# A change to a kernel

A Trainium2 kernel in raw Bass. Each change is traced through the code before it is run; then its result is given, and at the end why.

## The inputs

From the reference program:

~~~python
kernel_name = 'mk_seq_postln_d1_jaxref_r8_e10f01'
~~~

The reference program's inputs, by name, type and shape:

~~~text
L0_attn_x: float32 [8, 512, 128]
L0_attn_Wq: float32 [128, 128]
L0_attn_bq: float32 [128]
L0_attn_Wk: float32 [128, 128]
L0_attn_bk: float32 [128]
L0_attn_Wv: float32 [128, 128]
L0_attn_bv: float32 [128]
L0_attn_Wo: float32 [128, 128]
L0_attn_bo: float32 [128]
L0_attn_phase_modulators: float32 [16, 16]
L0_attn_interference_weights: float32 [16]
L0_ffn_index_b: int32 [256]
L0_ffn_index_t: int32 [256]
L0_ffn_sw1: float32 [64, 128]
L0_ffn_sb1: float32 [64]
L0_ffn_sw2: float32 [64, 128]
L0_ffn_sb2: float32 [64]
L0_ffn_sw3: float32 [128, 64]
L0_ffn_sb3: float32 [128]
L0_ffn_s_ln_g: float32 [64]
L0_ffn_s_ln_b: float32 [64]
L0_ffn_sg_w: float32 [1, 128]
L0_ffn_sg_b: float32 [1]
L0_ffn_eg_w: float32 [8, 128]
L0_ffn_eg_b: float32 [8]
L0_ffn_exp_bias: float32 [8]
L0_ffn_ew1: float32 [8, 64, 128]
L0_ffn_eb1: float32 [8, 64]
L0_ffn_ew2: float32 [8, 64, 128]
L0_ffn_eb2: float32 [8, 64]
L0_ffn_ew3: float32 [8, 128, 64]
L0_ffn_eb3: float32 [8, 128]
L0_ffn_sel_ln_g: float32 [64]
L0_ffn_sel_ln_b: float32 [64]
~~~

## The kernel

This version passes the check below. Parts that the changes do not touch are left out, as marked.

~~~python
from contextlib import ExitStack
import numpy as np
import concourse.bass as bass
from concourse import mybir
ALU = mybir.AluOpType
ACT = mybir.ActivationFunctionType
AX = mybir.AxisListType
F32 = mybir.dt.float32
F32R = mybir.dt.float32r
I32 = mybir.dt.int32
I16 = mybir.dt.int16
BF16 = mybir.dt.bfloat16
P = 128
B, S, E = 8, 512, 128
H, D = 16, 8
W = 16
HID = 64
EXPERTS = 8
M = 256
NB = 4
NG = B // NB
T = S // P
GT = NB * T
NT = B * T
UNITS = NG * H
L = 32
# ... lines 27 to 31 left out
NEWTON_STEPS = 3
SLOTS = 3
# ... lines 34 to 59 stand in the diff
def steps_of(u, usual, last):
    return last if u == UNITS - 1 else usual
# ... lines 62 to 66 left out
A = D + 1
VPAD = (SLOTS - 1) * A
LOOP_TILES, LOOP_CHUNKS = 2, GT // 2
TAIL_TILES, TAIL_CHUNKS = 4, GT // 4
HALF = TAIL_CHUNKS // 2
KERR = 2.7e-18 * 1e6
COS_ONE = 2.0 ** -12 / KERR * 0.99
B_LINKS = 5
# ... lines 75 to 84 stand in the diff
            return ctx.enter_context(nc.sbuf_tensor(name, shape, dt))
        def sem(name):
            return ctx.enter_context(nc.semaphore(name))
        x_group = sb("x_group", [P, NB * S])
        comb = sb("comb", [P, NT, E])
        s_t = sb("s_t", [P, 2, T * NB * S])
        x_rows = s_t[:, 1, 0:NT * E].rearrange("p (j e) -> p j e", e=E)
        probs = sb("probs", [P, 2, T * NB * S])
# ... lines 93 to 99 left out
        v_pad = sb("v_pad", [P, 2, GT, A + 2 * VPAD])
        r_z = sb("r_z", [P, GT * SLOTS])
        x_y = sb("x_y", [P, X_COLS])
        x_p = sb("x_p", [P, X_COLS])
# ... lines 104 to 110 stand in the diff
        w_head = sb("w_head", [P, 2, 3, L])
        b_head = sb("b_head", [P, 2, 3])
        c2 = sb("c2", [P, W, H])
        c2_head = sb("c2_head", [P, 1, W])
        iw = sb("iw", [P, W])
        half_pi = sb("half_pi", [P, 1])
# ... lines 117 to 119 left out
        sw12_t = sb("sw12_t", [P, 2 * HID])
        sw3 = comb[:, NT - 3:NT - 1, :].rearrange("p a (c h) -> p a c h", h=HID)
        sw3_t = sb("sw3_t", [P, 2, P])
        rows = sb("rows", [P, 5, E])
        BO, SB12, SB3, LN_S, LN_X = range(5)
        class Chunk:
# ... lines 126 to 131 left out
            def part(self, t0, k):
                return Chunk(k, [b[:, t0:t0 + k, :] for b in self.buffers])
# ... lines 134 to 143 left out
        x_bo = x_group[:].rearrange("p (k e) -> p k e", e=E)
# ... lines 145 to 150 left out
        MT = M // P
        EC = EXPERTS * HID // P
# ... lines 153 to 158 left out
        tail = new_chunk(GT + 2 * MT, from_tail_memory)
        rest, moe = tail.part(0, GT), tail.part(GT, 2 * MT)
        ew = scratch(3 * EC * P).rearrange("p (i c d) -> p i c d", i=3, c=EC)
        ew_t = scratch((3 * EC + 1) * P).rearrange("p (c d) -> p c d", d=P)
        eb12 = scratch(2 * EXPERTS * HID).rearrange("p (i n) -> p i n", i=2)
        zx = scratch(MT * (EC + 1) * P).rearrange("p (j c n) -> p j c n", j=MT, c=EC + 1)
        G = 1 + EXPERTS
        gate_rows = scratch(P)
        gate_t = scratch(G)
# ... lines 168 to 171 left out
        gates = scratch(MT * G).rearrange("p (j g) -> p j g", j=MT)
        biased = scratch(MT * EXPERTS).rearrange("p (j g) -> p j g", j=MT)
        chosen = scratch(MT * EXPERTS).rearrange("p (j g) -> p j g", j=MT)
# ... lines 175 to 180 stand in the diff
        bound = probs[:, 1, 4 * W * H:]
# ... lines 182 to 193 left out
        psum = ctx.enter_context(nc.psum_tensor("psum", [P, 8, S], F32))
# ... lines 195 to 198 left out
        def products_of(v, wg):
            return psum[:, 7, :] if wg == NWG - 1 else o_ps[(v * (NWG - 1) + wg) % 2]
        names = ("x_loaded x2_loaded sw3_zeroed w_loaded ffw_loaded pm_loaded xg_loaded masks_zeroed b_loaded masks_ready xn_stored "
                 "i_loaded i_ready e_loaded e_zeroed ew_turned ew_ready gathered scattered m_pe m_dve m_act "
                 "x_squared b_step st_shared  r_ready r_max ones_ready w_summed bound_chain flag_ready "
                 "c_free c_staged c_proj c_qkv c_vturned c_v c_scores c_angle c_cos c_max c_exp c_sum c_turned "
# ... lines 205 to 211 stand in the diff
        x_dram = a["L0_attn_x"].rearrange("b (t p) e -> p (b t) e", p=P)
        out_dram = a["out"].rearrange("b (t p) e -> p (b t) e", p=P)
        x1_dram = a["x1"].rearrange("(j p) e -> p j e", p=P)
        def on_all(ap, n):
            return ap.rearrange("(o n) -> o n", o=1).broadcast_to([P, n])
# ... lines 217 to 223 stand in the diff
        class Linked:
            def __init__(self, dve, chain, base):
# ... lines 226 to 231 left out
        C_TILE = W * C_WAVE
        C_UNIT = T * C_TILE
# ... lines 234 to 332 left out
        def _(sp):
# ... lines 334 to 360 left out
                sp.dma_start(loop_chunk.xr, x_dram[:, tile, :]).then_inc(s["xr_loaded"], 16)
                sp.wait_ge(s["x1_ready"], k + 1)
                sp.dma_start(x1_dram[:, tile, :], loop_chunk.x1).then_inc(s["x1_stored"], 16)
                sp.wait_ge(s["y2_ready"], k + 2)
                sp.dma_start(out_dram[:, tile, :], loop_chunk.y).then_inc(s["out_stored"], 16)
            tile = slice(GT - LOOP_TILES, GT)
            sp.dma_start(loop_chunk.xr, x_dram[:, tile, :]).then_inc(s["xr_loaded"], 16)
# ... lines 368 to 374 left out
            sp.dma_start(x1_dram[:, tile, :], loop_chunk.x1).then_inc(s["x1_stored"], 16)
# ... lines 376 to 387 left out
            sp.dma_start(out_dram[:, tile, :], loop_chunk.y).then_inc(s["out_stored"], 16)
            for ready, act_ready, dram, src, stored in (("x1_ready", "x1_act", x1_dram, rest.x1, "x1_stored"),
# ... lines 390 to 394 left out
                sp.dma_start(dram[:, GT + n:NT, :], src[:, n:GT, :]).then_inc(s[stored], 16)
            sp.wait_ge(s["x1_stored"], ALL_STORED)
            sp.wait_ge(s["out_stored"], ALL_STORED)
        @block.gpsimd
        def _(pool):
# ... lines 400 to 405 stand in the diff
                                    pattern=[[-1, P]], channel_multiplier=1).then_inc(s["masks_ready"], 1)
            def stage(n, p, done=s["staged"]):
# ... lines 408 to 412 left out
            def rstd_pool(k, norm):
                ch, n, base = loop_chunk, k * NORMS + norm + 1, (k * NORMS + norm) * 4
# ... lines 415 to 426 left out
                pool.wait_ge(s["rstd_chain"], base + 3)
                nc.gpsimd.tensor_tensor(var, var, t, ALU.add).then_inc(s["rstd_chain"], 1)
                pool.wait_ge(s["rstd_chain"], base + 4)
                nc.gpsimd.tensor_tensor(y, var, minus_half[:], ALU.pow).then_inc(s["rstd_ready"], 1)
            def add_rows(ch, k, loaded):
# ... lines 432 to 444 stand in the diff
            stage(0, 0)
# ... lines 446 to 449 left out
            with pool.If(fast == 1):
                def pair_of_units(g, i, last=False):
                    for half in range(2):
# ... lines 453 to 455 left out
                        if g == 1 and half == 0:
                            k = i - H // 2
                            pool.wait_ge(s["comb_done"], H)
                            pool.wait_ge(s["y2_ready"], k + 1)
                            nc.gpsimd.tensor_copy(comb_chunk, comb[:, bass.ds(k * LOOP_TILES, LOOP_TILES), :]) \
                                .then_inc(s["cs_ready"], 1)
# ... lines 462 to 469 stand in the diff
                with pool.Fori(0, H // 2) as i:
# ... lines 471 to 475 left out
            with pool.Else():
# ... lines 477 to 482 left out
                with pool.Fori(0, LOOP_CHUNKS) as k:
                    pool.wait_ge(s["c_free"], UNITS + 1)
                    pool.wait_ge(s["y2_ready"], k + 1)
                    nc.gpsimd.tensor_copy(comb_chunk, comb[:, bass.ds(k * LOOP_TILES, LOOP_TILES), :]) \
                        .then_inc(s["cs_ready"], 1)
                    add_rows(loop_chunk, k, k * 16 + 16)
                    rstd_pool(k, 0)
# ... lines 490 to 503 stand in the diff
                pool.indirect_dma_start(a["out"].rearrange("b t e -> (b t) e"), bass.IndirectOffsetOnAxis(index[:, 2, j:j + 1], 0),
                                        moe.y[:, j, :], None).then_inc(s["scattered"], 16)
            pool.wait_ge(s["scattered"], 16 * MT)
        @block.scalar
        def _(act):
# ... lines 509 to 531 left out
            scales = [act.alloc_register(f"scale{n}") for n in range(2)]
            with act.If(fast == 1):
                for g in range(NG):
                    with act.Fori(g * H // 2, (g + 1) * H // 2) as i:
                        for p in range(2):
                            u = i * 2 + p
                            act.wait_ge(s["st_copied"], u * T + T)
                            for w in range(WA):
                                act.reg_load(scales[(p + w) % 2], c2[0:1, w, bass.ds(u - g * H, 1)].bitcast(I32))
# ... lines 541 to 546 stand in the diff
                cos_act(act)
                with act.Fori(0, LOOP_CHUNKS) as k:
                    exp_of_h(loop_chunk, k)
            def copy_tile(stage, c, done, n=TAIL_TILES):
                ch, k, t0 = chunk_of(c)
                act.wait_ge(s[f"ff_pe{stage}"], k + 1)
                nc.scalar.activation(ch.tt[:, 0:n, :].rearrange("p k e -> p (k e)"), tail_bank(stage, c)[:, 0:n * E], ACT.Copy) \
                    .then_inc(s[done], 1)
            def scale_tiles(src, dst, chunks, done):
                for c in chunks:
                    for j in range(c * TAIL_TILES, (c + 1) * TAIL_TILES):
                        last = nc.scalar.activation(dst[:, j, :], src[:, j, :], ACT.Identity, bias=tail.shift[:, j, :],
                                                    scale=tail.rstd[:, j, :])
                    last.then_inc(s[done], 1)
# ... lines 561 to 563 left out
            act.wait_ge(s["ln_ready"], 1)
            scale_tiles(tail.y, tail.x1, range(HALF, TAIL_CHUNKS), "x1_act")
            for c in range(HALF, TAIL_CHUNKS):
                copy_tile(3, c, "tt_act")
            for c in range(TAIL_CHUNKS):
# ... lines 569 to 574 stand in the diff
            nc.scalar.activation(moe.e, moe.h[:, :, 0:HID], ACT.Sigmoid).then_inc(s["m_act"], 1)
# ... lines 576 to 627 stand in the diff
                return psum[:, 4:8, :] if first and j % 2 else prep
# ... lines 629 to 694 left out
        def tile_of(bank, j, n=E):
            return bank[:, j * E:j * E + n]
        def ff_pe(pe, stage, ch, k, bank, source=None, ready=None):
            if stage == 1:
                for j in range(ch.k):
                    last = nc.tensor.transpose(tile_of(bank, j), source[:, j, :], ident[:])
                last.then_inc(s["ff_pe1"], 1)
            if stage == 2:
                pe.wait_ge(s["ff_dve1"], k + 1)
                for j in range(ch.k):
                    last = nc.tensor.matmul(tile_of(bank, j), ch.tt[:, j, :], w_o[:], start=True, stop=True)
                last.then_inc(s["ff_pe2"], 1)
            if stage == 3:
                pe.wait_ge(*(ready or (s["x1_ready"], k + 1)))
                for j in range(ch.k):
                    last = nc.tensor.transpose(tile_of(bank, j), ch.x1[:, j, :], ident[:])
                last.then_inc(s["ff_pe3"], 1)
            if stage == 4:
                pe.wait_ge(*(ready or (s["ff_dve3"], k + 1)))
                for j in range(ch.k):
                    last = nc.tensor.matmul(tile_of(bank, j), ch.tt[:, j, :], sw12_t[:], start=True, stop=True)
                last.then_inc(s["ff_pe4"], 1)
            if stage == 6:
                pe.wait_ge(s["ff_dve5"], k + 1)
                for j in range(ch.k // 2):
                    last = nc.tensor.transpose(tile_of(bank, j), ch.u[:, 2 * j:2 * j + 2, :].rearrange("p a h -> p (a h)"),
                                               ident[:])
                last.then_inc(s["ff_pe6"], 1)
            if stage == 7:
                pe.wait_ge(s["ff_dve6"], k + 1)
                for j in range(ch.k):
                    last = nc.tensor.matmul(tile_of(bank, j), ch.tt[:, j // 2, :], sw3_t[:, j % 2, :], start=True, stop=True)
                last.then_inc(s["ff_pe7"], 1)
# ... lines 728 to 732 left out
        def tile_stats(ch, src):
            for j in range(ch.k):
                last = nc.vector.bn_stats(ch.stats[:, j, :], src[:, j, :])
            return last
        def rstd_of(link, ch, n):
            var, y, t = ch.var, ch.rstd, ch.nt
            mean_e, sq_e, mean_o, sq_o = (ch.stats[:, :, i:i + 1] for i in (1, 2, 4, 5))
            nc.vector.tensor_tensor(ch.mean, mean_e, mean_o, ALU.add)
            nc.vector.tensor_tensor(t, mean_e, mean_o, ALU.subtract)
            link(nc.vector.tensor_tensor(var, sq_e, sq_o, ALU.add))
            nc.vector.tensor_scalar(ch.mean, ch.mean, 0.5, None, ALU.mult)
            nc.vector.tensor_scalar(var, var, 1.0 / n, EPS, ALU.mult, ALU.add)
            link(nc.vector.scalar_tensor_tensor(out=y, in0=t, scalar=0.25, in1=t, op0=ALU.mult, op1=ALU.mult))
            link(nc.vector.tensor_tensor(var, var, y, ALU.add))
            link(nc.vector.tensor_scalar(t.bitcast(I32), var.bitcast(I32), 1, None, ALU.logical_shift_right))
            link(nc.vector.tensor_scalar(y.bitcast(I32), t.bitcast(I32), -1.0, RSQRT_MAGIC, ALU.mult, ALU.add))
            for _ in range(NEWTON_STEPS):
                link(nc.vector.scalar_tensor_tensor(out=t, in0=y, scalar=-0.5, in1=y, op0=ALU.mult, op1=ALU.mult))
                link(nc.vector.tensor_tensor(t, t, var, ALU.mult))
                link(nc.vector.scalar_tensor_tensor(out=y, in0=t, scalar=1.5, in1=y, op0=ALU.add, op1=ALU.mult))
        def scaled(ch, src, dst):
            for j in range(ch.k):
                last = nc.vector.tensor_scalar(dst[:, j, :], src[:, j, :], ch.mean[:, j, :], ch.rstd[:, j, :],
                                               ALU.subtract, ALU.mult)
            return last
# ... lines 758 to 760 left out
        def ff_dve(dve, stage, ch, k, bank, link):
# ... lines 762 to 793 left out
                nc.vector.tensor_copy(ch.tt[:, 0:ch.k // 2, :], src[:, 0:ch.k // 2, :]).then_inc(s["ff_dve6"], 1)
            if stage == 7:
                dve.wait_ge(s["ff_pe7"], k + 1)
                dve.wait_ge(s["x1b_ready"], k + 1)
                link(nc.vector.tensor_tensor(ch.xb, src, ch.x1b, ALU.add))
                tile_stats(ch, ch.xb).then_inc(s["stats_ready"], 1)
            if stage == 7.5:
                scaled_by_pool(dve, ch, ch.xb, ch.y, k, 2).then_inc(s["y2_ready"], 1)
# ... lines 802 to 821 stand in the diff
        def experts_weights_dve(dve):
# ... lines 823 to 825 left out
            nc.vector.tensor_copy(gate_t, psum[:, 3, 0:G]).then_inc(s["ew_ready"], 1)
        def experts_weights_pe(pe):
            pe.wait_ge(s["e_loaded"], E_LOADS)
            for i in range(3):
# ... lines 830 to 852 stand in the diff
            for j in range(MT):
                for c in range(EC):
                    nc.tensor.transpose(tile_of(psum[:, 4 + j, :], c), zx[:, j, c, :], ident[:])
                last = nc.tensor.transpose(tile_of(psum[:, 6, :], 1 + j), zx[:, j, EC, :], ident[:])
            last.then_inc(s["m_pe"], 1)
# ... lines 858 to 866 left out
        def wide(ap, n):
            return ap.broadcast_to([P, MT, n])
        def two(bank):
            return bank[:, 0:MT * E].rearrange("p (j e) -> p j e", e=E)
        mask = chosen.rearrange("p j (e o) -> p j e o", o=1).broadcast_to([P, MT, EXPERTS, HID])
        def experts_hidden_dve(dve, link):
# ... lines 873 to 881 stand in the diff
                                               wide(eb12[:, i:i + 1, :], EXPERTS * HID), ALU.add)
            link(last)
            dve.wait_ge(s["m_act"], 1)
            scores = gates[:, :, 1:G]
# ... lines 886 to 903 left out
            nc.vector.tensor_tensor(pair, pair, best.broadcast_to([P, MT, 2]), ALU.subtract).then_inc(s["m_dve"], 1)
# ... lines 905 to 915 stand in the diff
            link(nc.vector.tensor_tensor(pair, pair, best.broadcast_to([P, MT, 2]), ALU.mult))
            dve.wait_ge(s["m_pe"], 4)
            nc.vector.tensor_copy(moe.tt[:, 0, :], psum[:, 6, 0:P])
            nc.vector.tensor_copy(zx_t[:, :, EC, :], psum[:, 6, P:(1 + MT) * P].rearrange("p (j e) -> p j e", e=P))
            for j in range(MT):
                last = nc.vector.tensor_copy(zx_t[:, j, 0:EC, :].rearrange("p c n -> p (c n)"), psum[:, 4 + j, :])
            last.then_inc(s["m_dve"], 1)
# ... lines 923 to 933 left out
        def tail_dve(dve):
            link = Linked(dve, s["chain"], LOOP_CHUNKS * CHUNK_LINKS)
            chunks = [chunk_of(c)[:2] for c in range(TAIL_CHUNKS)]
            def src(stage, c):
                return tail_bank(stage, c).rearrange("p (k e) -> p k e", e=E)
# ... lines 939 to 945 stand in the diff
            link(last)
            link(tile_stats(rest, rest.y))
# ... lines 948 to 958 left out
            for c, (ch, k) in enumerate(chunks):
                dve.wait_ge(s["ff_pe4"], k + 1)
                nc.vector.tensor_tensor(ch.h, src(4, c), rows[:, SB12:SB12 + 1, :].broadcast_to([P, ch.k, E]), ALU.add) \
                    .then_inc(s["ff_dve4"], 1)
                dve.wait_ge(s["ff_dve4"], k + 1)
                last = nc.vector.tensor_tensor(ch.u, ch.h[:, :, 0:HID], ch.h[:, :, HID:E], ALU.mult)
            link(last)
# ... lines 966 to 1004 stand in the diff
                pe.wait_ge(s["x_loaded" if g == 0 else "x2_loaded"], 16)
# ... lines 1006 to 1028 left out
            with pe.If(fast == 1):
# ... lines 1030 to 1037 left out
                for u in range(UNITS):
                    g, p, k = u // H, u % 2, (u - H) // 2
                    def ff_step(m):
                        if g == 1 and m in FF_STEPS:
# ... lines 1042 to 1044 left out
                            if stage in (1, 6):
                                pe.wait_ge(s["st_copied"], min(u + 1, UNITS - 1) * T + T)
                            ff_pe(pe, stage, loop_chunk, k, ff_bank, comb_chunk)
                    for w in range(WA):
                        for v, n in due(u, w, PRODUCT_STEPS, LAST_PRODUCT_STEPS):
                            piece_pe(pe, n, v)
# ... lines 1051 to 1066 stand in the diff
                        if w == 1:
                            ff_step(p * WA + w)
# ... lines 1069 to 1076 left out
            with pe.Else():
                cos_pe(pe)
                with pe.Fori(0, LOOP_CHUNKS) as k:
                    pe.wait_ge(s["cs_ready"], k + 1)
                    for stage in STAGES:
                        ff_pe(pe, stage, loop_chunk, k, ff_bank, comb_chunk)
                experts_weights_pe(pe)
# ... lines 1084 to 1090 stand in the diff
            dve.wait_ge(s["pm_loaded"], 32)
            nc.vector.tensor_scalar(iw[:], iw[:], 1.0 / W, None, ALU.mult)
            nc.vector.tensor_scalar(pm[:, 1, :], pm[:, 0, :], float(1 / (2 * np.pi)), MAGIC, ALU.mult, ALU.add).then_inc(s["c2_step"], 1)
# ... lines 1094 to 1163 left out
            dve.wait_ge(s["ffw_turned"], 1)
            nc.vector.tensor_copy(sw12_t[:], psum[:, 7, 0:P])
            nc.vector.tensor_copy(sw3_t[:].rearrange("p a n -> p (a n)"), psum[:, 7, P:3 * P]).then_inc(s["ffw_ready"], 1)
# ... lines 1167 to 1186 stand in the diff
                    rz = r_z[:, 0:GT * n].rearrange("p (j r) -> p j r", r=n)
# ... lines 1188 to 1214 left out
                for u in range(UNITS):
# ... lines 1216 to 1218 left out
                    for w in range(WA):
# ... lines 1220 to 1227 left out
                        if g == 1 and w == 1 and m in FF_STEPS:
# ... lines 1229 to 1237 stand in the diff
                            ff_dve(dve, FF_STEPS[m], loop_chunk, k, ff_bank, link)
                    if g == 1 and p == 1:
                        assert link.n == CHUNK_LINKS, (link.n, CHUNK_LINKS)
                weigh(UNITS - 1, LAST_TURN_STEPS[WA])
# ... lines 1242 to 1247 stand in the diff
                    for stage in STAGES:
# ... lines 1249 to 1257 left out
def kernel(**inputs):
# ... lines 1259 to 1264 left out
    for name in _INS:
        x = _np.ascontiguousarray(inputs[name])
        arrays[f"in_{name}_dram"] = x
        args[name] = nc.dram_tensor(f"in_{name}_dram", x.shape, _mybir.dt.from_np(x.dtype), kind="ExternalInput").ap()
    args["x1"] = nc.dram_tensor("x1_dram", (4096, 128), _mybir.dt.float32, kind="Internal").ap()
    args["x_next"] = nc.dram_tensor("x_next_dram", (128, 2048), _mybir.dt.float32, kind="Internal").ap()
    args["out"] = nc.dram_tensor("out_0_dram", _OUT, _mybir.dt.float32, kind="ExternalOutput").ap()
# ... lines 1272 to 1274 left out
~~~

## The check

Each version is built for the chip and then run in the instruction-level simulator with its race detector on. The run must end, and the outputs must be finite and agree with the reference within bounds. A version can fail by a data race, a semaphore race, a deadlock, NaN or inf, wrong values, a read of memory that it has not written, or a refusal by the build. The simulator fills memory that was never written with NaN and refuses most reads of bytes that still belong to an earlier tile.

## Change 1, to the kernel above

~~~diff
--- before.py
+++ after.py
@@ -34,26 +34,27 @@
 W_GROUPS = [(0, 3), (3, 3), (6, 3), (9, 3), (12, 3), (15, 1)]
 WA = W - 1
 X_COLS = NB * S
-PIECES = T
+SHARED_B = 2
+ACT_LAST = T * X_COLS - (NB - SHARED_B) * S
+PIECES = T + 1
 LOG2_E = float(np.log2(np.e))
 LOWEST_Y = -126.0
-EXP2_A, EXP2_S, EXP2_Q, EXP2_V, EXP2_D = (1.2068494796143518, 28.58770553111555, 353.9273245574775,
-                                          4.874036037051856, -971.8423292959362)
-PIECE_OPS = 8
+EXP2_A, EXP2_B, EXP2_C, EXP2_D = 5.5933580, 42.364143, 197.45122, 12068.066
+EXP2_ONE = 12068.069
+PIECE_OPS = 7
 PIECE_LINKS = 5
-PIECE_STEPS = {0: (0, 2), 1: (2, 5), 2: (5, 6), 3: (6, 8), 4: (8, 9), 5: (9, 11), 6: (11, 14), 7: (14, 16), 8: (16, 18),
-               9: (18, 21), 10: (21, 22), 11: (22, 23), 12: (23, 26), 13: (26, 29), 14: (29, 32)}
-PRODUCT_STEPS = {5: 0, 9: 1, 13: 2, WA + 1: 3}
+PIECE_STEPS = {0: (0, 3), 1: (3, 5), 2: (5, 6), 3: (6, 8), 4: (8, 10), 5: (10, 12), 6: (12, 15), 7: (15, 18), 8: (18, 19),
+               9: (19, 21), 10: (21, 22), 11: (22, 24), 12: (24, 27), 13: (27, 31), 14: (31, 35)}
+PRODUCT_STEPS = {5: 0, 7: 1, 10: 2, 14: 3, WA + 1: 4}
 COPY_STEPS = {2: 0, 5: 1, 8: 2, 11: 3, 14: 4, WA + 1: 5}
 TURN_STEPS = {4: 0, 7: 1, 10: 2, 13: 3, WA: 4, WA + 2: 5}
-LAST_PIECE_STEPS = {0: (0, 3), 1: (3, 6), 2: (6, 8), 3: (8, 11), 4: (11, 14), 5: (14, 16), 6: (16, 19), 7: (19, 22),
-                    8: (22, 24), 9: (24, 27), 10: (27, 30), 11: (30, 32)}
-LAST_PRODUCT_STEPS = {4: 0, 7: 1, 10: 2, 12: 3}
-LAST_COPY_STEPS = {2: 0, 5: 1, 8: 2, 11: 3, 12: 4, 14: 5}
-LAST_TURN_STEPS = {4: 0, 7: 1, 10: 2, 12: 3, 13: 4, WA: 5}
+LAST_PIECE_STEPS = {0: (0, 3), 1: (3, 5), 2: (5, 7), 3: (7, 10), 4: (10, 12), 5: (12, 15), 6: (15, 18), 7: (18, 20),
+                    8: (20, 23), 9: (23, 26), 10: (26, 28), 11: (28, 31), 12: (31, 35)}
+LAST_PRODUCT_STEPS = {4: 0, 7: 1, 9: 2, 12: 3, 14: 4}
+LAST_COPY_STEPS = {2: 0, 5: 1, 8: 2, 11: 3, 13: 4, 14: 5}
+LAST_TURN_STEPS = {4: 0, 7: 1, 10: 2, 13: 3, 14: 4, WA: 5}
 NWG = len(W_GROUPS)
-GROUP_AT = [0, 1, 2, 3, 4, 5]
-LAST_GROUP_AT = [0, 1, 2, 3, 5, 4]
+GROUP_AT = [0, 1, 2, 3, 5, 4]
 FIRST_OF = {w0: g for g, (w0, n) in enumerate(W_GROUPS)}
 LAST_OF = {w0 + n - 1: g for g, (w0, n) in enumerate(W_GROUPS)}
 SLOT_OF = {w: w - w0 for w0, n in W_GROUPS for w in range(w0, w0 + n)}
@@ -75,10 +76,10 @@
 E_LOADS = 16 * 11
 ALL_STORED = 16 * (1 + LOOP_CHUNKS + 2)
 MOE_DONE = 7
-FF_STEPS = {12: 1, 13: 2, 14: 2.5, 15: 3, 16: 4, 20: 5, 22: 5.5, 25: 5.7, 27: 6, 28: 7, 29: 7.5}
+FF_STEPS = {12: 1, 13: 2, 14: 2.5, 15: 3, 16: 4, 23: 5, 24: 5.5, 25: 5.7, 27: 6, 28: 7, 29: 7.5}
 NORMS = 3
 EXPERTS_STEP = 8
-FF_EXP_STEP = 18
+FF_EXP_STEP = 19
 def postln_kernel(nc, a):
     with ExitStack() as ctx:
         def sb(name, shape, dt=F32):
@@ -104,7 +105,8 @@
         x_next = x_p[:]
         x_2k = sb("x_2k", [P, X_COLS], BF16)
         x_n = x_2k[:].bitcast(I16)
-        c2_last = sb("c2_last", [P, H])
+        c2_last = sb("c2_last", [P, 2, H])
+        ln_one = sb("ln_one", [P, 1])
         ident = sb("ident", [P, P])
         w_qkv = sb("w_qkv", [P, 3, E])
         b_qkv = sb("b_qkv", [P, 3, H])
@@ -175,6 +177,7 @@
         best = scratch(MT).rearrange("p (j o) -> p j o", o=1)
         pair = scratch(MT * 2).rearrange("p (j g) -> p j g", j=MT)
         order = sb("order", [P, EXPERTS])
+        one_row = sb("one_row", [P, P])
         index = sb("index", [P, 3, MT], I32)
         flag = sb("flag", [P, 1], I32)
         x_sq = x_y[:, 0:NT + 1]
@@ -205,7 +208,7 @@
                  "c_copied c_out c_tile c_chain "
                  "c2_step cos_done x_turned x_copied staged proj_done qkv_ready scores_done max_done mrow_done "
                  "qa_ready st_done st_copied exp_done pv_done o_copied ot_done rz_done norm_done sum_done comb_done chain "
-                 "ffw_turned ffw_ready xr_loaded bo_loaded xb_ready cs_ready x1_ready x1_stored y2_ready out_stored "
+                 "ffw_turned ffw_ready xr_loaded bo_loaded bo_added xb_done xb_ready cs_ready x1_ready x1_stored y2_ready out_stored "
                  "ff_pe1 ff_pe2 ff_pe3 ff_pe4 ff_pe6 ff_pe7 ff_dve1 ff_dve3 ff_dve4 ff_dve5 ff_dve6 ff_exp "
                  "x1b_ready stats_ready rstd_chain rstd_ready ln_ready x1_act tt_act piece_ready piece_used piece_chain u_act y2_act").split()
         s = {n: sem(n) for n in names}
@@ -217,7 +220,9 @@
         def chunk_of(c):
             return tail.part(c * TAIL_TILES, TAIL_TILES), LOOP_CHUNKS + c, GT + c * TAIL_TILES
         def tail_bank(stage, c):
-            return psum[:, {1: (0, 1, 2, 3), 2: (4, 5, 6, 7), 3: (0, 1, 2, 3), 4: (4, 5, 6, 7), 6: (0, 1, 2, 3), 7: (7, 0, 1, 2)}[stage][c], :]
+            if stage == 6:
+                return psum[:, c % 3, c // 3 * (S // 2):(c // 3 + 1) * (S // 2)]
+            return psum[:, (0 if stage in (1, 3) else 4) + c, :]
         def one_way(eng):
             eng.wait_ge(s["flag_ready"], 1)
             return eng.value_load(flag[0:1, 0:1], min_val=0, max_val=1)
@@ -400,6 +405,7 @@
             nc.gpsimd.memset(ident[:], 0.0).then_inc(s["masks_zeroed"], 1)
             nc.gpsimd.memset(minus_half[:], -0.5)
             nc.gpsimd.memset(quarter[:], 0.25)
+            nc.gpsimd.memset(one_row[:], 1.0)
             nc.gpsimd.memset(w_head[:], 0.0).then_inc(s["masks_zeroed"], 1)
             pool.wait_ge(s["masks_zeroed"], 2)
             nc.gpsimd.affine_select(out=ident[:], in_=ident[:], compare_op=ALU.not_equal, fill=1.0, base=0,
@@ -432,13 +438,10 @@
                 pool.wait_ge(s["xr_loaded"], loaded)
                 nc.gpsimd.tensor_tensor(ch.xb, ch.xr, rows[:, BO:BO + 1, :].broadcast_to([P, ch.k, E]), ALU.add) \
                     .then_inc(s["xb_ready"], 1)
-            def add_sb3(ch, k, ready=None):
-                pool.wait_ge(*(ready or (s["x1_ready"], k + 1)))
+            def add_sb3(ch, k):
+                pool.wait_ge(s["x1_ready"], k + 1)
                 nc.gpsimd.tensor_tensor(ch.x1b, ch.x1, rows[:, SB3:SB3 + 1, :].broadcast_to([P, ch.k, E]), ALU.add) \
                     .then_inc(s["x1b_ready"], 1)
-            def add_bo():
-                pool.wait_ge(s["bo_loaded"], 16)
-                nc.gpsimd.tensor_tensor(x_bo, x_bo, rows[:, BO:BO + 1, :].broadcast_to([P, GT, E]), ALU.add).then_inc(s["xb_ready"], 1)
             pool.wait_ge(s["w_loaded"], 16 * 3)
             pool.wait_ge(s["b_step"], B_LINKS)
             pool.wait_ge(s["c2_step"], 7)
@@ -462,8 +465,6 @@
                             add_rows(loop_chunk, k, k * 16 + 16)
                             rstd_pool(k, 0)
                             add_sb3(loop_chunk, k)
-                        if last and half:
-                            add_bo()
                         if g == 1 and half == 1:
                             rstd_pool(i - H // 2, 1)
                             rstd_pool(i - H // 2, 2)
@@ -490,14 +491,11 @@
                     add_sb3(loop_chunk, k)
                     rstd_pool(k, 1)
                     rstd_pool(k, 2)
-                add_bo()
             pool.wait_ge(s["i_ready"], 1)
             pool.wait_ge(s["x1_stored"], ALL_STORED)
             for j in range(MT):
                 pool.indirect_dma_start(moe.x1[:, j, :], None, a["x1"], bass.IndirectOffsetOnAxis(index[:, 2, j:j + 1], 0)) \
                     .then_inc(s["gathered"], 16)
-            for c in range(TAIL_CHUNKS):
-                add_sb3(*chunk_of(c)[:2], (s["x1_act"], c - HALF + 1) if c >= HALF else None)
             pool.wait_ge(s["m_dve"], MOE_DONE)
             pool.wait_ge(s["out_stored"], ALL_STORED)
             for j in range(MT):
@@ -541,6 +539,10 @@
                                 if g == 1 and p * WA + w == FF_EXP_STEP:
                                     exp_of_h(loop_chunk, i - H // 2)
                                 act.wait_ge(s["pv_done"], u * WA + (w + 2))
+                                if w == WA - 1:
+                                    nc.scalar.activation(probs[:, (p + w) % 2, 0:ACT_LAST], s_t[:, p, 0:ACT_LAST], ACT.Exp,
+                                                         bias=ln_one[:, 0:1], scale=scales[(p + w) % 2]).then_inc(s["exp_done"], 1)
+                                    continue
                                 nc.scalar.activation(probs[:, (p + w) % 2, :], s_t[:, p, :], ACT.Exp,
                                                      scale=scales[(p + w) % 2]).then_inc(s["exp_done"], 1)
             with act.Else():
@@ -569,6 +571,10 @@
                 ch, k = chunk_of(c)[:2]
                 act.wait_ge(s["ff_dve4"], k + 1)
                 nc.scalar.activation(ch.e, ch.h[:, :, 0:HID], ACT.Sigmoid).then_inc(s["ff_exp"], 1)
+            act.wait_ge(s["ln_ready"], 2)
+            scale_tiles(tail.u, tail.u, range(HALF, TAIL_CHUNKS), "u_act")
+            for c in range(TAIL_CHUNKS):
+                copy_tile(6, c, "ff_dve6", TAIL_TILES // 2)
             act.wait_ge(s["m_dve"], 2)
             nc.scalar.activation(gates, gates, ACT.Sigmoid).then_inc(s["m_act"], 1)
             act.wait_ge(s["m_dve"], 3)
@@ -576,52 +582,51 @@
             act.preload_act_table(ACT.Exp)
             act.wait_ge(s["m_dve"], 4)
             nc.scalar.activation(pair, pair, ACT.Exp).then_inc(s["m_act"], 1)
-            act.wait_ge(s["ln_ready"], 2)
-            scale_tiles(tail.u, tail.u, range(0, HALF), "u_act")
-            for c in range(TAIL_CHUNKS):
-                copy_tile(6, c, "ff_dve6", TAIL_TILES // 2)
             act.wait_ge(s["ln_ready"], 3)
             scale_tiles(tail.xb, tail.y, range(HALF, TAIL_CHUNKS), "y2_act")
         def piece_dve(dve, n, op, u, p, h):
             piece, base = u * PIECES + n, (u * PIECES + n) * PIECE_LINKS
-            scores = s_t[:, p, n * X_COLS:(n + 1) * X_COLS]
-            scale = c2_last[:, h:h + 1]
+            w, start, cols = (W - 1, n * X_COLS, X_COLS) if n < T else (WA - 1, ACT_LAST, T * X_COLS - ACT_LAST)
+            scores = s_t[:, p, start:start + cols]
+            scale = c2_last[:, w - (WA - 1), h:h + 1]
+            at, y, t = x_n[:, 0:cols], x_y[:, 0:cols], x_p[:, 0:cols]
             if op == 0:
                 dve.wait_ge(s["piece_ready"], piece + 1)
-                nc.vector.tensor_scalar(x_n, scores, scale, LOWEST_Y, ALU.mult, ALU.max).then_inc(s["piece_chain"], 1)
+                nc.vector.tensor_scalar(at, scores, scale, LOWEST_Y, ALU.mult, ALU.max).then_inc(s["piece_chain"], 1)
             if op == 1:
                 dve.wait_ge(s["piece_chain"], base + 1)
-                nc.vector.scalar_tensor_tensor(out=x_y[:], in0=scores, scalar=scale, in1=x_n, op0=ALU.mult, op1=ALU.subtract) \
+                nc.vector.scalar_tensor_tensor(out=y, in0=scores, scalar=scale, in1=at, op0=ALU.mult, op1=ALU.subtract) \
                     .then_inc(s["piece_chain"], 1)
             if op == 2:
                 dve.wait_ge(s["piece_chain"], base + 2)
-                nc.vector.tensor_scalar(x_n, x_n, 127.0, 128.0, ALU.add, ALU.mult)
+                nc.vector.tensor_scalar(at, at, 127.0, 128.0, ALU.add, ALU.mult)
             if op == 3:
                 dve.wait_ge(s["piece_used"], piece + 1)
-                nc.vector.scalar_tensor_tensor(out=x_p[:], in0=x_y[:], scalar=EXP2_A, in1=x_y[:], op0=ALU.add, op1=ALU.mult) \
+                nc.vector.scalar_tensor_tensor(out=t, in0=y, scalar=EXP2_A, in1=y, op0=ALU.add, op1=ALU.mult) \
                     .then_inc(s["piece_chain"], 1)
             if op == 4:
                 dve.wait_ge(s["piece_chain"], base + 3)
-                nc.vector.tensor_scalar(x_y[:], x_y[:], EXP2_V, None, ALU.add)
+                nc.vector.scalar_tensor_tensor(out=t, in0=t, scalar=EXP2_B, in1=y, op0=ALU.add, op1=ALU.mult) \
+                    .then_inc(s["piece_chain"], 1)
             if op == 5:
-                nc.vector.scalar_tensor_tensor(out=x_p[:], in0=x_p[:], scalar=EXP2_S, in1=x_p[:], op0=ALU.add, op1=ALU.mult) \
+                dve.wait_ge(s["piece_chain"], base + 4)
+                nc.vector.scalar_tensor_tensor(out=t, in0=t, scalar=EXP2_C, in1=t, op0=ALU.add, op1=ALU.mult) \
                     .then_inc(s["piece_chain"], 1)
             if op == 6:
-                dve.wait_ge(s["piece_chain"], base + 4)
-                nc.vector.scalar_tensor_tensor(out=x_p[:], in0=x_p[:], scalar=EXP2_Q, in1=x_y[:], op0=ALU.add, op1=ALU.mult) \
-                    .then_inc(s["piece_chain"], 1)
-            if op == 7:
                 dve.wait_ge(s["piece_chain"], base + 5)
-                nc.vector.scalar_tensor_tensor(out=x_p[:], in0=x_p[:], scalar=EXP2_D, in1=x_2k[:], op0=ALU.add, op1=ALU.mult) \
+                nc.vector.scalar_tensor_tensor(out=t, in0=t, scalar=EXP2_D, in1=x_2k[:, 0:cols], op0=ALU.add, op1=ALU.mult) \
                     .then_inc(s["piece_ready"], 1)
         def piece_pe(pe, n, u):
             pe.wait_ge(s["piece_ready"], u * PIECES + (n + 2))
             if n == 0:
-                pe.wait_ge(s["o_copied"], u * NWG + 2)
-            for b in range(NB):
-                last = nc.tensor.matmul(products_of(u, NWG - 1)[L * b:L * b + SLOTS * A, :],
-                                        v_pad[:, u % 2, b * T + n, VPAD:VPAD + SLOTS * A],
-                                        x_p[:, b * S:(b + 1) * S], start=(n == 0), stop=(n == PIECES - 1))
+                pe.wait_ge(s["o_copied"], max(u * NWG + 1, 2))
+            wg, kt = (NWG - 1, n) if n < T else (LAST_OF[WA - 1], T - 1)
+            c0 = VPAD if n < T else VPAD - A * SLOT_OF[WA - 1]
+            for b in range(NB) if n < T else range(SHARED_B, NB):
+                at = b * S if n < T else (b - SHARED_B) * S
+                last = nc.tensor.matmul(products_of(u, wg)[L * b:L * b + SLOTS * A, :],
+                                        v_pad[:, u % 2, b * T + kt, c0:c0 + SLOTS * A],
+                                        x_p[:, at:at + S], start=(n == 0), stop=(n == T - 1 or (n == T and u < UNITS - 1)))
             last.then_inc(s["piece_used"], 1)
         def prep_pe(pe, step, n, p, group, first=False):
             def banks(j):
@@ -802,20 +807,53 @@
         CHUNK_LINKS = 1 + 3 + 2 + 1
         STAGES = (1, 2, 2.5, 3, 4, 5, 5.5, 5.7, 6, 7, 7.5)
         def tail_pe(pe):
+            def chunk_stage(stage, c, ready=None):
+                ch, k, t0 = chunk_of(c)
+                ff_pe(pe, stage, ch, k, tail_bank(stage, c), comb[:, t0:t0 + ch.k, :], ready)
             pe.wait_ge(s["comb_done"], UNITS)
             pe.wait_ge(s["y2_ready"], LOOP_CHUNKS + 1)
-            for stage in (1, 2, 3, 4, 6, 7):
-                if stage == 6:
-                    pe.wait_ge(s["ew_ready"], 1)
-                    experts_hidden_pe(pe)
-                if stage == 7:
-                    experts_turn_pe(pe)
-                    pe.wait_ge(s["ff_dve6"], LOOP_CHUNKS + TAIL_CHUNKS)
+            for stage in (1, 2):
                 for c in range(TAIL_CHUNKS):
-                    ch, k, t0 = chunk_of(c)
-                    ready = {3: (s["x1_act"], c - HALF + 1), 4: (s["tt_act"], c - HALF + 1)}[stage] if stage in (3, 4) and c >= HALF else None
-                    ff_pe(pe, stage, ch, k, tail_bank(stage, c), comb[:, t0:t0 + ch.k, :], ready)
+                    chunk_stage(stage, c)
+            for c in range(TAIL_CHUNKS):
+                chunk_stage(3, c, (s["x1_act"], c - HALF + 1) if c >= HALF else None)
+            for c in range(TAIL_CHUNKS):
+                chunk_stage(4, c, (s["tt_act"], c - HALF + 1) if c >= HALF else None)
+            for c in range(TAIL_CHUNKS):
+                if c == 3:
+                    pe.wait_ge(s["ff_dve6"], LOOP_CHUNKS + 1)
+                chunk_stage(6, c)
+            pe.wait_ge(s["gathered"], 16 * MT)
+            for j in range(MT):
+                last = nc.tensor.transpose(tile_of(psum[:, 3, :], j), moe.x1[:, j, :], ident[:])
+            last.then_inc(s["m_pe"], 1)
+            for c in range(TAIL_CHUNKS):
+                bank, (ch, k, t0) = tail_bank(7, c), chunk_of(c)
+                nc.tensor.matmul(bank.rearrange("p (k e) -> p k e", e=E), one_row[0:1, :],
+                                 rows[0:1, SB3:SB3 + 1, :].broadcast_to([1, TAIL_TILES, E]), start=True, stop=False)
+                pe.wait_ge(s["ff_dve6"], k + 1)
+                for j in range(ch.k):
+                    last = nc.tensor.matmul(tile_of(bank, j), ch.tt[:, j // 2, :], sw3_t[:, j % 2, :], start=False,
+                                            stop=(j == ch.k - 1))
+                last.then_inc(s["ff_pe7"], 1)
+            pe.wait_ge(s["ew_ready"], 1)
+            pe.wait_ge(s["m_dve"], 1)
+            for j in range(MT):
+                nc.tensor.matmul(psum[:, 2, E * MT + j * G:E * MT + (j + 1) * G], moe.tt[:, j, :], gate_t, start=True, stop=True)
+            for j in range(MT):
+                last = nc.tensor.matmul(tile_of(psum[:, 2, :], j), moe.tt[:, j, :], sw12_t[:], start=True, stop=True)
+            last.then_inc(s["m_pe"], 1)
+            for i in range(2):
+                for j in range(MT):
+                    pe.wait_ge(s["xb_done"], 2 * i + j + 1)
+                    last = nc.tensor.matmul(psum[:, 4 + 2 * i + j, :], moe.tt[:, j, :],
+                                            ew_t[:, i * EC:(i + 1) * EC, :].rearrange("p c d -> p (c d)"), start=True, stop=True)
+            last.then_inc(s["m_pe"], 1)
+            experts_turn_pe(pe)
             experts_down_pe(pe)
+        def residual_dve(dve):
+            dve.wait_ge(s["bo_loaded"], 16)
+            nc.vector.tensor_tensor(x_bo, x_bo, rows[:, BO:BO + 1, :].broadcast_to([P, GT, E]), ALU.add).then_inc(s["bo_added"], 1)
         def experts_memory_dve():
             nc.vector.memset(ew_t[:, 3 * EC, :], 0.0).then_inc(s["e_zeroed"], 1)
             nc.vector.memset(zx, 0.0)
@@ -830,23 +868,6 @@
                 for c in range(EC):
                     nc.tensor.transpose(tile_of(psum[:, i, :], c), ew[:, i, c, :], ident[:])
             nc.tensor.transpose(psum[:, 3, 0:G], gate_rows[0:G, :], ident[0:G, 0:G]).then_inc(s["ew_turned"], 1)
-        def experts_hidden_pe(pe):
-            pe.wait_ge(s["gathered"], 16 * MT)
-            for j in range(MT):
-                last = nc.tensor.transpose(tile_of(psum[:, 0, :], j), moe.x1[:, j, :], ident[:])
-            last.then_inc(s["m_pe"], 1)
-            pe.wait_ge(s["m_dve"], 1)
-            for j in range(MT):
-                nc.tensor.matmul(psum[:, 1, j * G:(j + 1) * G], moe.tt[:, j, :], gate_t, start=True, stop=True)
-            for j in range(MT):
-                last = nc.tensor.matmul(tile_of(psum[:, 2, :], j), moe.tt[:, j, :], sw12_t[:], start=True, stop=True)
-            last.then_inc(s["m_pe"], 1)
-            pe.wait_ge(s["ff_dve4"], LOOP_CHUNKS + TAIL_CHUNKS)
-            for i in range(2):
-                for j in range(MT):
-                    last = nc.tensor.matmul(psum[:, 4 + 2 * i + j, :], moe.tt[:, j, :],
-                                            ew_t[:, i * EC:(i + 1) * EC, :].rearrange("p c d -> p (c d)"), start=True, stop=True)
-            last.then_inc(s["m_pe"], 1)
         def experts_turn_pe(pe):
             pe.wait_ge(s["m_dve"], 5)
             nc.tensor.transpose(tile_of(psum[:, 6, :], 0), moe.u[:, 0:MT, :].rearrange("p a h -> p (a h)"), ident[:])
@@ -873,9 +894,10 @@
             def by_expert(ap):
                 return ap.rearrange("p j (e h) -> p j e h", h=HID)
             dve.wait_ge(s["m_pe"], 2)
-            nc.vector.tensor_tensor(gates, psum[:, 1, 0:MT * G].rearrange("p (j g) -> p j g", g=G),
+            nc.vector.tensor_tensor(gates, psum[:, 2, MT * E:MT * (E + G)].rearrange("p (j g) -> p j g", g=G),
                                     wide(gate_b[:, 0:G].rearrange("p (o g) -> p o g", o=1), G), ALU.add).then_inc(s["m_dve"], 1)
             nc.vector.tensor_tensor(moe.h[:, 0:MT, :], two(psum[:, 2, :]), wide(rows[:, SB12:SB12 + 1, :], E), ALU.add)
+            tile_stats(rest, rest.xb)
             dve.wait_ge(s["m_pe"], 3)
             for i in range(2):
                 last = nc.vector.tensor_tensor(hx[:, i, :, :], psum[:, 4 + 2 * i:6 + 2 * i, :],
@@ -905,11 +927,12 @@
             link(nc.vector.tensor_tensor(moe.u, moe.h[:, :, 0:HID], moe.h[:, :, HID:E], ALU.mult))
             dve.wait_ge(s["m_act"], 2)
             link(nc.vector.tensor_tensor(moe.u, moe.u, moe.e, ALU.mult))
-        def experts_down_dve(dve, link):
+        def experts_down_dve(dve, link, rest_out):
             for j in range(MT):
                 nc.vector.tensor_tensor(zx[:, j, 0:EC, :].rearrange("p c (e h) -> p (c e) h", h=HID), mask[:, j, :, :],
                                         moe.u[:, MT + j:MT + j + 1, :].broadcast_to([P, EXPERTS, HID]), ALU.mult)
             nc.vector.tensor_copy(zx[:, :, EC, 0:EXPERTS], chosen).then_inc(s["m_dve"], 1)
+            rest_out()
             dve.wait_ge(s["m_act"], 3)
             link(nc.vector.tensor_reduce(best, pair, AX.X, ALU.add))
             link(nc.vector.reciprocal(best, best))
@@ -939,7 +962,7 @@
             def shifts(ch):
                 nc.vector.scalar_tensor_tensor(out=ch.shift, in0=ch.mean, scalar=-1.0, in1=ch.rstd,
                                                op0=ALU.mult, op1=ALU.mult).then_inc(s["ln_ready"], 1)
-            dve.wait_ge(s["xb_ready"], LOOP_CHUNKS + 1)
+            dve.wait_ge(s["bo_added"], 1)
             for c, (ch, k) in enumerate(chunks):
                 dve.wait_ge(s["ff_pe2"], k + 1)
                 last = nc.vector.tensor_tensor(ch.y, src(2, c), x_bo[:, c * TAIL_TILES:(c + 1) * TAIL_TILES, :], ALU.add)
@@ -966,39 +989,41 @@
             for c in range(TAIL_CHUNKS):
                 last = gated(c)
             link(last)
-            tile_stats(rest, rest.u)
+            link(tile_stats(rest, rest.u))
+            rstd_of(link, rest, HID)
+            shifts(rest)
+            own = tail.part(0, HALF * TAIL_TILES)
+            link(scaled(own, own.u, own.u))
+            dve.wait_ge(s["u_act"], TAIL_CHUNKS - HALF)
+            link(nc.vector.tensor_tensor(rest.u, rest.u, rows[:, LN_S:LN_S + 1, 0:HID].broadcast_to([P, GT, HID]), ALU.mult))
+            nc.vector.tensor_tensor(rest.u, rest.u, rows[:, LN_S:LN_S + 1, HID:E].broadcast_to([P, GT, HID]), ALU.add) \
+                .then_inc(s["ff_dve5"], TAIL_CHUNKS)
             dve.wait_ge(s["m_pe"], 1)
-            nc.vector.tensor_copy(moe.tt[:, 0:MT, :], two(psum[:, 0, :])).then_inc(s["m_dve"], 1)
+            nc.vector.tensor_copy(moe.tt[:, 0:MT, :], two(psum[:, 3, :])).then_inc(s["m_dve"], 1)
+            for c, (ch, k) in enumerate(chunks):
+                dve.wait_ge(s["ff_pe7"], k + 1)
+                dve.wait_ge(*((s["x1_act"], c - HALF + 1) if c >= HALF else (s["x1_ready"], k + 1)))
+                last = nc.vector.tensor_tensor(ch.xb, src(7, c), ch.x1, ALU.add).then_inc(s["xb_done"], 1)
+            dve.wait_ge(s["xb_done"], TAIL_CHUNKS)
             experts_hidden_dve(dve, link)
             link(tile_stats(moe, moe.u))
-            rstd_of(link, tail, HID)
-            shifts(tail)
-            own = tail.part(HALF * TAIL_TILES, GT - HALF * TAIL_TILES + 2 * MT)
-            link(scaled(own, own.u, own.u))
-            dve.wait_ge(s["u_act"], HALF)
-            shared, expert = tail.part(0, GT + MT), tail.part(GT + MT, MT)
-            for at, op, done in ((0, ALU.mult, None), (HID, ALU.add, s["ff_dve5"])):
-                last = nc.vector.tensor_tensor(expert.u, expert.u, wide(rows[:, LN_X:LN_X + 1, at:at + HID], HID), op)
-                last = nc.vector.tensor_tensor(shared.u, shared.u, rows[:, LN_S:LN_S + 1, at:at + HID].broadcast_to([P, GT + MT, HID]), op)
-                if done is None:
-                    link(last)
-                else:
-                    last.then_inc(done, TAIL_CHUNKS)
-                    dve.wait_ge(done, LOOP_CHUNKS + TAIL_CHUNKS)
-            experts_down_dve(dve, link)
-            for c, (ch, k) in enumerate(chunks):
-                dve.wait_ge(s["ff_pe7"], k + 1)
-                dve.wait_ge(s["x1b_ready"], k + 1)
-                nc.vector.tensor_tensor(ch.xb, src(7, c), ch.x1b, ALU.add)
+            rstd_of(link, moe, HID)
+            link(scaled(moe, moe.u, moe.u))
+            shared, expert = moe.part(0, MT), moe.part(MT, MT)
+            for at, op in ((0, ALU.mult), (HID, ALU.add)):
+                nc.vector.tensor_tensor(shared.u, shared.u, wide(rows[:, LN_S:LN_S + 1, at:at + HID], HID), op)
+                link(nc.vector.tensor_tensor(expert.u, expert.u, wide(rows[:, LN_X:LN_X + 1, at:at + HID], HID), op))
+            def rest_out():
+                rstd_of(link, rest, E)
+                shifts(rest)
+                for ch, k in chunks[:HALF]:
+                    scaled(ch, ch.xb, ch.y).then_inc(s["y2_ready"], 1)
+            experts_down_dve(dve, link, rest_out)
             experts_sum_dve(dve, link)
-            done = tail.part(0, GT + MT)
+            done = moe.part(0, MT)
             link(tile_stats(done, done.xb))
             rstd_of(link, done, E)
-            shifts(done)
-            for ch, k in chunks[:HALF]:
-                scaled(ch, ch.xb, ch.y).then_inc(s["y2_ready"], 1)
-            experts = tail.part(GT, MT)
-            scaled(experts, experts.xb, experts.y).then_inc(s["m_dve"], 1)
+            scaled(done, done.xb, done.y).then_inc(s["m_dve"], 1)
         @block.tensor
         def _(pe):
             def turn_x(g):
@@ -1051,16 +1076,16 @@
                         pe.wait_ge(s["exp_done"], u * WA + (w + 1))
                         if w in FIRST_OF:
                             wg = FIRST_OF[w]
-                            pe.wait_ge(s["o_copied"], max(u * NWG + (wg + 1 if wg >= 2 else wg), 2))
+                            pe.wait_ge(s["o_copied"], max(u * NWG + (wg + 1 if wg >= 2 else 2 * wg), 2))
                         c0 = VPAD - A * SLOT_OF[w]
                         for kt in range(T):
-                            for b in range(NB):
+                            for b in range(SHARED_B if w == WA - 1 and kt == T - 1 else NB):
                                 at = (kt * NB + b) * S
                                 last = nc.tensor.matmul(
                                     products_of(u, wg)[L * b:L * b + SLOTS * A, :], v_pad[:, p, b * T + kt, c0:c0 + SLOTS * A],
                                     probs[:, (p + w) % 2, at:at + S],
                                     start=(kt == 0 and w in FIRST_OF),
-                                    stop=(kt == T - 1 and w in LAST_OF))
+                                    stop=(w in LAST_OF and kt == (T - 2 if u == UNITS - 1 and w == WA - 1 and b >= SHARED_B else T - 1)))
                         last.then_inc(s["pv_done"], 1)
                         for v, at in due(u, w, TURN_STEPS, LAST_TURN_STEPS):
                             turn_products(v, at)
@@ -1084,7 +1109,8 @@
                 tail_pe(pe)
         @block.vector
         def _(dve):
-            nc.vector.memset(half_pi[:], float(np.pi / 2)).then_inc(s["piece_ready"], 1)
+            nc.vector.memset(half_pi[:], float(np.pi / 2))
+            nc.vector.memset(ln_one[:], float(np.log(EXP2_ONE))).then_inc(s["piece_ready"], 1)
             nc.vector.memset(comb[:, NT - 3:NT - 1, :], 0.0).then_inc(s["sw3_zeroed"], 1)
             nc.vector.memset(m_pad[:], 0.0).then_inc(s["xg_loaded"], 16)
             nc.vector.memset(ones, 1.0)
@@ -1167,20 +1193,22 @@
             dve.wait_ge(s["ffw_ready"], 1)
             nc.vector.memset(psum[:, 7, :], 0.0).then_inc(s["o_copied"], 2)
             dve.wait_ge(s["c2_step"], 7)
-            nc.vector.tensor_scalar(c2_last[:], c2[:, W - 1, :], LOG2_E, None, ALU.mult).then_inc(s["piece_used"], 1)
+            nc.vector.tensor_scalar(c2_last[:], c2[:, WA - 1:W, :], LOG2_E, None, ALU.mult).then_inc(s["piece_used"], 1)
             dve.wait_ge(s["st_shared"], T // 2)
             dve.wait_ge(s["piece_used"], 1)
             fast = one_way(dve)
             with dve.If(fast == 1):
                 def copy_products(v, at):
-                    wg = steps_of(v, GROUP_AT, LAST_GROUP_AT)[at]
+                    wg = GROUP_AT[at]
                     if wg == NWG - 1:
-                        dve.wait_ge(s["piece_used"], v * PIECES + (PIECES + 1))
+                        dve.wait_ge(s["piece_used"], v * PIECES + (T + 1))
                     else:
                         dve.wait_ge(s["pv_done"], v * WA + (sum(W_GROUPS[wg]) + 3))
+                        if wg == LAST_OF[WA - 1]:
+                            dve.wait_ge(s["piece_used"], v * PIECES + (PIECES + 1))
                     nc.vector.tensor_copy(o_sb[:, at % 2, :], products_of(v, wg)).then_inc(s["o_copied"], 1)
                 def weigh(v, at):
-                    w0, n = W_GROUPS[steps_of(v, GROUP_AT, LAST_GROUP_AT)[at]]
+                    w0, n = W_GROUPS[GROUP_AT[at]]
                     n1 = v * NWG + (at + 1)
                     dve.wait_ge(s["ot_done"], n1)
                     ot = ot_ps[:, :, 0:n * A].rearrange("p j (r e) -> p j r e", e=A)
@@ -1229,9 +1257,11 @@
                             ff_dve(dve, FF_STEPS[m], loop_chunk, k, ff_bank, link)
                         if u + 1 < UNITS:
                             prep_dve(dve, w, u + 1, 1 - p)
-                        elif w == 1:
+                        elif w == 5:
                             dve.wait_ge(s["exp_done"], u * WA)
                             experts_memory_dve()
+                        elif w == 7:
+                            residual_dve(dve)
                         elif w == EXPERTS_STEP:
                             experts_weights_dve(dve)
                         if g == 1 and w != 1 and m in FF_STEPS:
@@ -1242,6 +1272,7 @@
                 tail_dve(dve)
             with dve.Else():
                 experts_memory_dve()
+                residual_dve(dve)
                 cos_dve(dve)
                 with dve.Fori(0, LOOP_CHUNKS) as k:
                     link = Linked(dve, s["chain"], k * CHUNK_LINKS)
~~~

### Trace

1. Inventory, in diff order.
 - Constants: PIECES 4→5, PIECE_OPS 8→7, new polynomial, step tables, GROUP_AT, FF_STEPS, FF_EXP_STEP.
 - Buffers: `c2_last` [P,2,H], `ln_one`, `one_row`. Semaphores `bo_added`, `xb_done`.
 - `tail_bank`: stage 6 packs into half banks of 0–2, stage 7 uses banks 4–7.
 - Pool: memset of `one_row`; `add_bo` and the tail `add_sb3` go.
 - ACT: the w=14 exp covers 0:ACT_LAST with a bias; tail scaling of u and stage 6 copies move earlier.
 - `piece_dve`, `piece_pe`: piece 4 is w=14, kt=3, b=2,3.
 - `tail_pe`, `experts_hidden_dve`, `tail_dve`: new order, bias by a K=1 matmul, rest and moe normalised apart.
 - PE main loop: `o_copied` waits, stop flags. DVE: `copy_products`, `weigh`, w=5 memory, w=7 `residual_dve`.

2. Piece geometry. T=4, X_COLS=2048, so ACT_LAST = 8192−1024 = 7168. Offset (kt·NB+b)·S for kt=3, b=2 is 14·512 = 7168. ACT stops there, PE at w=14 reads kt=3 only for `range(SHARED_B ...)` = b 0,1, and piece 4 multiplies b 2,3 at `(b - SHARED_B) * S`. The halves partition the columns exactly.

3. Are the two halves of w=14 on one scale? With q = y³+Ay²+By, the result is q²+Cq+D. C·B/D = 8364.9/12068 = 0.69314, (B²+CA)/D = 0.24023, (2AB+C)/D = 0.0556, which are the series of 2^y. ACT adds ln(12068.069) as bias. `c2_last[:, w - (WA - 1), h]` picks row 0 for w=14, from `c2[:, WA - 1:W, :]`. Scales agree.

4. `piece_chain` now rises on ops 0,1,3,4,5: five, equal to PIECE_LINKS. Op 4 waits base+3, op 5 base+4, op 6 base+5. `t` is rewritten by op 3 after `piece_used` ≥ piece+1, the previous piece's PE read. Op 0 waits `piece_ready` piece+1, so `at` and `y` are free. Op 2 has no increment, but op 3's follows it on the same engine and is waited on before op 6 reads `x_2k`. Closed.

5. Do the step tables deadlock? 35 ops. Normal unit: piece ends at ops 6,13,20,27,34 fall in w=3,6,9,13,14; products at 5,7,10,14,16. Op 3 of pieces 1–4 (10,17,24,31) is at w=5,7,12,14, against previous products at 5,7,10,14. Each wait is met by a PE step whose own input is earlier.
 Last unit: ends at w=3,5,8,10,12, products 4,7,9,12,14. Op 17 is at DVE w=6 yet needs the PE product at w=7. That product needs op 13 (w=5); to reach w=7, PE passes w=6, whose group 2 needs `o_copied` for at=0, copied at w=2, and the ACT exp. The printed lines give PE no need of a later DVE step there. No cycle.

6. PSUM groups. Group 4 of unit v is in o_ps[(5v+4)%2]; next unit's group 0 is in the other bank, group 1 in the same. Group 1 waits `u * NWG + 2`: initial 2 plus six copies per unit makes 6u+2 exactly after the group 4 copy. Group 0 waits 6u, four copies of u−1, group 3 included. Piece 0 in bank 7 waits 6u+1, the fifth copy, which is group 5. For u=0, max(...,2) holds.
 Group 4's copy waits `pv_done` v·15+18; ACT's wait for w+2 before reusing a two-deep probs slot implies an initial 3, so this is all 15. It also waits `piece_used` 5v+6 = 1+5v+5. Group 5 waits 5v+5, piece 3 done. Ordered.

7. Start and stop. Piece 4 has start False, after w=12's start in the same quadrant. In the last unit it is issued at w=14 before the w=14 products, hence stop on kt=2 for b≥2. In others it comes last with stop True. The Trainium skill says a matmul without first_mm accumulates where the bit is set, and matmuls write in program order, so sums are right.

8. Who writes the new operands before their reads? `ln_one`: DVE memset at the start; ACT's w=14 exp follows `pv_done`, whose PE products follow DVE's `o_copied`. `one_row`: Pool memset before the `masks_zeroed` increment that Pool waits on; PE reaches it long after Pool's later signals. `rows` SB3: Pool used it in the loop's `add_sb3`, and `y2_ready` 9 follows through `x1b_ready`. Closed.

9. `residual_dve` at w=7 of the last unit waits `bo_loaded`. The SP line for that load is left out. The old code had Pool wait on it before `rstd_pool(…,1)`, so it cannot depend on stage 5.7 or later; w=5 raises `e_zeroed` earlier. `tail_dve` waits `bo_added`. In the Else branch it stands before the loop; the unseen SP line decides that, a residual risk off the fast path.

10. Tail PE stage 6. Banks 0,1,2 and, for c=3, columns 256:512 of bank 0. Could PE write bank 0 while ACT reads it? `pe.wait_ge(s["ff_dve6"], LOOP_CHUNKS + 1)` is ACT's copy of c=0. Width 256 fits two transposes. Stage 3 reads of these banks ended before stage 4 (`tt_act`, `ff_dve3`). Bank 3 then takes the gathered transposes, also free.

11. Stage 7. Bias start=True over [P,4,E] is 512 columns, one bank; four matmuls accumulate. K=1 operands are both in partition 0. Stage 4 data in banks 4–7 were read by DVE before `ff_dve5`, awaited in stage 6. DVE adds `ch.x1` after `ff_pe7` and `x1_act` or `x1_ready`, then increments `xb_done`. The hidden matmul for bank 4+2i+j waits `xb_done` 2i+j+1: the matching chunk. Gate outputs at bank 2 columns 256–273 match the DVE slice `MT * E:MT * (E + G)`; bank 2's stage 6 copy was awaited by `ff_dve6` k+1.

12. Tail waits round the engines. DVE: `ln_ready` 2, `u_act` 2 (ACT chunks 2,3), `ff_dve5` +4, `m_pe` 1, `m_dve` 1, `ff_pe7`. ACT: sigmoids, `ln_ready` 2, u scaling, copies, then `m_dve` 2,3,4, `ln_ready` 3. PE: gather, stage 7, `m_dve` 1. `rest_out` raises `ln_ready` 3 before waiting `m_act` 3, which ACT gives first. No cycle. `rest_out` rewrites `rest.rstd` only after `u_act`; `rest.stats` is rewritten after the linked u statistics. `m_dve` 5, raised after the normalised `moe.u`, still precedes the turn, and the last `scaled(done, ...)` gives MOE_DONE.

13. Removed waits: Pool's tail `x1b_ready` had DVE's wait as its reader, replaced; `xb_ready` +1 replaced by `bo_added`. SBUF growth is under 1 KiB.

14. Forecast: no fault was found. The riskiest new access is piece 4's accumulation into group 4's bank a unit late, closed by `o_copied` ≥ 6u+2 and `piece_used` ≥ 5v+6. What remains is the unseen SP and prep lines.

Verdict before the run: it passes the check (chance of passing: 81 in 100).

### Result

The version passed the check. It also gave the right result on a Trainium2 chip.

## Why change 1 passed

A near version failed with a data race:

~~~text
PsumBankConflict: PSUM bank conflict (core 0): Activation READ(psum) and the earlier PE WRITE(psum) both use PSUM bank 0, partitions 0-31, and nothing orders them: the earlier instruction is PE instruction #10829 and engine Activation is only synchronized with PE instructions through #10827.
Prior Instruction I-14064 :  PE Matmult out=[dt.float32@psum_set+384:[[4096, 128], [1, 128]]] in=[dt.float32@ident_set:[[128, 128], [1, 128]], dt.float32@probs_set+13184:[[16384, 128], [1, 128]]] start_tensor_calc=True stop_tensor_calc=True is_transpose=True tile_size=(128, 128) tile_position=(0, 0)  update:S[ff_pe6]++1
[cut]
~~~

From that version to this one:

~~~diff
--- before.py
+++ after.py
@@ -222,5 +222,5 @@
         def tail_bank(stage, c):
             if stage == 6:
-                return psum[:, c // 2, c % 2 * (S // 2):(c % 2 + 1) * (S // 2)]
+                return psum[:, c % 3, c // 3 * (S // 2):(c // 3 + 1) * (S // 2)]
             return psum[:, (0 if stage in (1, 3) else 4) + c, :]
         def one_way(eng):
@@ -821,4 +821,6 @@
                 chunk_stage(4, c, (s["tt_act"], c - HALF + 1) if c >= HALF else None)
             for c in range(TAIL_CHUNKS):
+                if c == 3:
+                    pe.wait_ge(s["ff_dve6"], LOOP_CHUNKS + 1)
                 chunk_stage(6, c)
             pe.wait_ge(s["gathered"], 16 * MT)
~~~

The easiest place to break was the tail's stage 6, where four chunks share three banks. PE transposes a chunk, raises `ff_pe6`, and ACT's `copy_tile` reads it out. The rule, stated by the message and by the Trainium skill's PSUM page, is that two engines may not touch one bank and quadrant unordered, even at different columns.

The near version used `c // 2`, so chunks 0 and 1 shared bank 0. Its message names a PE transpose to `psum_set+384`, which is 256 + 128, the second tile of chunk 1's half. Activation was synchronized only through #10827, before #10829. The reader is likely ACT's copy of chunk 0, which needs only chunk 0's `ff_pe6`; nothing made PE wait for it.

Now `c % 3` puts chunks 0, 1 and 2 in banks 0, 1 and 2. Only chunk 3 returns to bank 0, columns 256 to 511, and before it stands `pe.wait_ge(s["ff_dve6"], LOOP_CHUNKS + 1)`. `LOOP_CHUNKS` is 8, so the count is 9: eight loop increments plus ACT's copy of chunk 0. ACT's later copies read banks 1 and 2, and its read of chunk 3 waits for that chunk's `ff_pe6`. The earlier kernel needed no such wait here, since stage 6 had banks 0 to 3, one per chunk.

The trace in hindsight. Step 10 decided it: it asked whether PE could write bank 0 while ACT reads it, and closed that with the `ff_dve6` wait. Step 14 ranked piece 4's accumulation as riskiest, while the near failure lay in stage 6.

Step 5 has one false number: "ends at w=3,5,8,10,12". `LAST_PIECE_STEPS` has `2: (5, 7)`, so op 6 falls in w=2; the ends are 2, 5, 8, 10, 12. The verdict is unchanged, since product 0 is at w=4.

Steps 5 and 9 rested in part on left-out PE and SP lines. The pass settles these on the branch that ran; the output does not show whether the Else branch of step 9 was run.

To carry over. When a change packs several chunks into fewer PSUM banks, check for each PE write that it is ordered against the other engine's read of the earlier chunk in that bank and quadrant, even at different columns.
